# A change to a kernel

A Trainium2 kernel in Tile for eight cores. Each change is traced through the code before it is run; then its result is given, and at the end why.

## The inputs

From the reference program:

~~~python
kernel_name = 'mk_adaln_d1_jaxref_r8_b87bcb'
_drawn_inputs = setup_float32
def setup_float32(seed: int=0):
    np.random.seed(seed)
    _w = jnp.asarray
    def _L0_attn_setup():
        import jax, jax.numpy as jnp
        import numpy as np
        NHEAD = 8
        ATTN_EPS = 1e-06
        LN_EPS = 1e-05
        def _layernorm(y, g, b):
            mu = jnp.mean(y, axis=-1, keepdims=True)
            var = jnp.var(y, axis=-1, keepdims=True)
            return (y - mu) * jax.lax.rsqrt(var + LN_EPS) * g + b
        key = jax.random.key(0)
        ks = jax.random.split(key, 6)
        B, L, D = (2, 1024, 128)
        s = 1.0 / np.sqrt(D)
        return {'x': jax.random.normal(ks[0], (B, L, D), jnp.float32), 'Wq': jax.random.normal(ks[1], (D, D), jnp.float32) * s, 'Wm': jax.random.normal(ks[2], (D, D), jnp.float32) * s, 'W1': jax.random.normal(ks[3], (D, 2 * D), jnp.float32) * s, 'W2': jax.random.normal(ks[4], (2 * D, D), jnp.float32) * (1.0 / np.sqrt(2 * D)), 'g1': jnp.ones((D,), jnp.float32), 'b1': jnp.zeros((D,), jnp.float32), 'g2': jnp.ones((D,), jnp.float32), 'b2': jnp.zeros((D,), jnp.float32)}
    _L0_attn_in = _L0_attn_setup()
    def _L0_ffn_setup():
        import jax, jax.numpy as jnp
        import numpy as np
        key = jax.random.key(0)
        k0, k1, k2, k3 = jax.random.split(key, 4)
        B, S, D, F, E = (8, 256, 128, 256, 8)
        x = jax.random.normal(k0, (B, S, D), dtype=jnp.float32)
        Wg = jax.random.normal(k1, (D, E), dtype=jnp.float32) * 0.02
        W1 = jax.random.normal(k2, (E, D, F), dtype=jnp.float32) * 0.02
        W2 = jax.random.normal(k3, (E, F, D), dtype=jnp.float32) * 0.02
        return {'x': x, 'Wg': Wg, 'W1': W1, 'W2': W2}
    _L0_ffn_in = _L0_ffn_setup()
    _L0_c = _w((lambda *s: np.random.randn(*s).astype(np.float32) * 0.05)(2, 128))
    _L0_wmod = _w((lambda *s: np.random.randn(*s).astype(np.float32) * 0.05)(128, 6 * 128) * 128 ** (-0.5))
    _d = {'L0_attn_x': _L0_attn_in['x'], 'L0_attn_Wq': _L0_attn_in['Wq'], 'L0_attn_Wm': _L0_attn_in['Wm'], 'L0_attn_W1': _L0_attn_in['W1'], 'L0_attn_W2': _L0_attn_in['W2'], 'L0_attn_g1': _L0_attn_in['g1'], 'L0_attn_b1': _L0_attn_in['b1'], 'L0_attn_g2': _L0_attn_in['g2'], 'L0_attn_b2': _L0_attn_in['b2'], 'L0_ffn_Wg': _L0_ffn_in['Wg'], 'L0_ffn_W1': _L0_ffn_in['W1'], 'L0_ffn_W2': _L0_ffn_in['W2'], 'L0_c': _L0_c, 'L0_wmod': _L0_wmod}
    _x0 = _d['L0_attn_x']
    _d['L0_attn_x'] = jax.random.normal(jax.random.fold_in(jax.random.key(0), 1), (2, 2048, 128), dtype=_x0.dtype)
    del _x0
    return _d
def setup_float32(seed=0):
    import zlib
    import numpy as np
    out = dict(_drawn_inputs(seed))
    spreads = {'L0_attn_g1': (1.0, 0.2),
     'L0_attn_b1': (0.0, 0.334),
     'L0_attn_g2': (1.0, 0.2),
     'L0_attn_b2': (0.0, 0.332)}
    factors = {'L0_ffn_Wg': 8.0, 'L0_ffn_W1': 8.0, 'L0_ffn_W2': 8.0}
    for name, (base, spread) in spreads.items():
        noise = np.random.default_rng([zlib.crc32(name.encode()), seed]).standard_normal(out[name].shape)
        drawn = base * np.exp(spread * noise) if base else spread * noise
        out[name] = jnp.asarray(drawn.astype(out[name].dtype))
    for name, factor in factors.items():
        out[name] = (out[name] * factor).astype(out[name].dtype)
    return out
def setup_inputs():
    return {k: jnp.asarray(v).astype(jnp.bfloat16) for k, v in setup_float32(0).items()}
~~~

## The kernel

This version passes the check below.

~~~python
from contextlib import ExitStack
from concourse import mybir
from concourse.libnrt import PhysicalAddress, get_dma_mask_from_physical, logical_to_physical_core_id
F32 = mybir.dt.float32
BF16 = mybir.dt.bfloat16
F16 = mybir.dt.float16
I32 = mybir.dt.int32
I16 = mybir.dt.int16
ALU = mybir.AluOpType
ACT = mybir.ActivationFunctionType
AX = mybir.AxisListType
ENG = mybir.EngineType
GROUPS = [list(range(8))]
SC = 2.0 ** -11
def input_shard_spec():
    return {"L0_attn_x": (None, ("core_a", "core_b", "hbm"), None)}
def kernel(tc, ins, outs):
    nc = tc.nc
    ins = {k: v[tuple(slice(None) for _ in v.shape)] for k, v in ins.items()}
    out = outs[0][:, :, :]
    with (
        tc.sbuf_pool(name="cst", bufs=1) as cst,
        tc.sbuf_pool(name="wrk", bufs=1) as wrk,
        nc.allow_low_precision(reason="16-bit operands of matmuls"),
        tc.manual_schedule(engines={ENG.PE, ENG.DVE, ENG.Activation, ENG.Pool, ENG.SP}),
    ):
        body(tc, nc, ins, out, cst, wrk)
def body(tc, nc, ins, out, cst, wrk):
    V, A, G, PE, SP = nc.vector, nc.scalar, nc.gpsimd, nc.tensor, nc.sync
    def sb(shape, dt, name):
        return wrk.tile(shape, dt, name=name, tag=name)
    def ct(shape, dt, name):
        return cst.tile(shape, dt, name=name, tag=name)
    pools = [tc.psum_pool(name="pa", bufs=1)]
    pp = [pools[0].__enter__()]
    def ps(tag, shape, dt, name):
        return pp[0].tile(shape, dt, name=name, tag=tag)
    def mm(o, l, r, start=True, stop=True, **kw):
        return PE.matmul(o, l, r, start=start, stop=stop, skip_group_check=True, **kw)
    kv_all = sb([128, 8, 66], F16, "kv_all")
    key_all = sb([128, 8, 4], F32, "key_all")
    thr_all = sb([128, 8, 1], F32, "thr_all")
    o_all = [sb([128, 8, 256], BF16, "o_all%d" % b) for b in range(2)]
    stack = ExitStack()
    cc = stack.enter_context(tc.collective(replica_groups=GROUPS, shared_outs=[kv_all[:], key_all[:], thr_all[:], o_all[0][:], o_all[1][:]], sems=7))
    x = sb([128, 2, 2, 128], BF16, "x")
    SP.dma_start(out=x[:], in_=ins["L0_attn_x"].rearrange("b (p t) d -> p b t d", t=2))
    cT = sb([128, 2], BF16, "cT")
    A.dma_start(out=cT[:], in_=ins["L0_c"].rearrange("b d -> d b"))
    A.preload_act_table_set("natural_log_exp_and_others")
    wmod = sb([128, 768], BF16, "wmod")
    SP.dma_start(out=wmod[:], in_=ins["L0_wmod"])
    wq = sb([128, 128], BF16, "wq")
    SP.dma_start(out=wq[:], in_=ins["L0_attn_Wq"])
    wmw2 = sb([128, 3, 128], BF16, "wmw2")
    SP.dma_start(out=wmw2[:, 0, :], in_=ins["L0_attn_Wm"])
    SP.dma_start(out=wmw2[:, 1:3, :], in_=ins["L0_attn_W2"].rearrange("(p k) d -> p k d", k=2))
    w1 = sb([128, 256], BF16, "w1")
    SP.dma_start(out=w1[:], in_=ins["L0_attn_W1"])
    gbc = sb([128, 4], BF16, "gbc")
    for i, n in enumerate(["g1", "g2", "b1", "b2"]):
        SP.dma_start(out=gbc[:, i:i + 1], in_=ins["L0_attn_" + n].rearrange("(d o) -> d o", o=1))
    wg = sb([128, 8], BF16, "wg")
    SP.dma_start(out=wg[:], in_=ins["L0_ffn_Wg"])
    wf1 = sb([128, 8, 256], BF16, "wf1")
    SP.dma_start(out=wf1[:], in_=ins["L0_ffn_W1"].rearrange("e d f -> d e f"))
    wf2 = sb([128, 8, 2, 128], BF16, "wf2")
    SP.dma_start(out=wf2[:], in_=ins["L0_ffn_W2"].rearrange("e (p k) d -> p e k d", k=2))
    ones = ct([128, 512], F16, "ones")
    V.memset(ones[:, 0:128], 1.0)
    V.memset(ones[:, 128:512], 1.0)
    epsL = ct([128, 1], F32, "epsL")
    V.memset(epsL[:], 1e-6 * SC)
    onesD = ct([128, 1], F16, "onesD")
    V.memset(onesD[:], 1.0 / 128)
    vt = sb([128, 4, 4, 33], F16, "vt")
    V.memset(vt[:, :, :, 32:33], 1.0)
    c1024 = ct([32, 128], BF16, "c1024")
    V.memset(c1024[:], 1024.0)
    c64 = ct([32, 128], BF16, "c64")
    V.memset(c64[:], 64.0)
    oneb = ct([32, 128], BF16, "oneb")
    V.memset(oneb[:], 1.0)
    eps = ct([128, 1], F32, "eps")
    V.memset(eps[:], 1e-5)
    neg1 = ct([128, 1], F32, "neg1")
    V.memset(neg1[:], -1.0)
    pos1 = ct([128, 1], F32, "pos1")
    V.memset(pos1[:], 1.0)
    ident = ct([128, 128], F16, "ident")
    G.affine_select(ident[:], ones[:, 0:128], [[-1, 128]], ALU.is_equal, 0.0, base=0, channel_multiplier=1)
    identb = ct([128, 128], BF16, "identb")
    G.tensor_copy(identb[:], ident[:])
    cmat = ct([128, 128], F16, "cmat")
    identE = ct([128, 128, 8], F16, "identE")
    maskh = ct([128, 8], F16, "maskh")
    mtmp = ct([128, 8], F16, "mtmp")
    G.affine_select(mtmp[:], ones[:, 0:8], [[-16, 8]], ALU.is_ge, 0.0, base=0, channel_multiplier=1)
    G.affine_select(maskh[:], mtmp[:], [[16, 8]], ALU.is_ge, 0.0, base=15, channel_multiplier=-1)
    mask = ct([128, 8, 16], F16, "mask")
    maskf = mask[:].rearrange("p h v -> p (h v)")
    G.tensor_copy(mask[:], maskh[:].unsqueeze(2).to_broadcast([128, 8, 16]))
    iot = ct([128, 32, 4], BF16, "iot")
    G.iota(iot[:], [[1, 32], [0, 4]], base=0, channel_multiplier=0, allow_small_or_imprecise_dtypes=True)
    L2 = ct([128, 2, 32], F16, "L2")
    l2t = ct([128, 2, 32], F16, "l2t")
    for i in range(2):
        G.affine_select(l2t[:, i, :], ones[:, 0:32], [[-4, 32]], ALU.is_ge, 0.0, base=-4 * i, channel_multiplier=1)
        G.affine_select(L2[:, i, :], l2t[:, i, :], [[4, 32]], ALU.is_ge, 0.0, base=3 + 4 * i, channel_multiplier=-1)
    L1 = ct([128, 32], F16, "L1")
    G.tensor_sub(L1[:], L2[:, 0, :], L2[:, 1, :])
    Lsh = L2[:, 1, :]
    bm = ct([128, 4], F16, "bm")
    V.reduce_max(bm[:], ident[:].rearrange("p (a j) -> p j a", j=4), axis=AX.X)
    tieC = ct([128, 8, 4], F32, "tieC")
    wscr, wtag = [None], ["B7"]
    def warm(n, cols=512):
        for _ in range(n):
            if wscr[0] is None:
                wscr[0] = ps(wtag[0], [128, 512], F32, "wscr")
            mm(wscr[0][:, 0:cols], ones[:, 0:128], ones[:, 0:cols])
    warm(3)
    qt = [ps("B%d" % (1 + b), [128, 256], F32, "qt%d" % b) for b in range(2)]
    qf = [ps("B%d" % (3 + b), [128, 256], F32, "qf%d" % b) for b in range(2)]
    for i in range(2):
        mm(qt[i][:], ones[:, 0:128], onesD[:].to_broadcast([128, 256]), stop=False)
        mm(qf[i][:], ones[:, 0:128], onesD[:].to_broadcast([128, 256]), stop=False)
    warm(2)
    st = sb([128, 4, 6], F32, "st")
    mv = sb([128, 4, 2], F32, "mv")
    ec = sb([128, 2], F32, "ec")
    rc = sb([128, 2], F32, "rc")
    sil = sb([128, 2], BF16, "sil")
    lnv = sb([128, 4], F32, "lnv")
    rstd1 = sb([128, 4], F32, "rstd1")
    xt = x[:].rearrange("p b t d -> p (b t) d")
    R128 = 128.0 ** 0.5
    m3 = sb([128, 1], F32, "m3")
    junk = sb([128, 128], F16, "junk")
    junk2 = sb([128, 128], F16, "junk2")
    A.activation(junk[:], xt[:, 3, :], ACT.Identity, scale=1.0 / (128.0 * R128), accum_out=m3[:])
    A.activation(ec[:], cT[:], ACT.Exp, scale=-1.0)
    A.activation(junk2[:], xt[:, 3, :], ACT.Square, bias=m3[:], scale=-1.0 / R128, accum_out=mv[:, 3, 1:2])
    A.activation(ec[:], ec[:], ACT.Identity, bias=pos1[:])
    for t in range(3):
        V.bn_stats(st[:, t, :], xt[:, t, :])
    for t in range(3):
        V.bn_aggr(mv[:, t, :], st[:, t, :])
    V.reciprocal(rc[:], ec[:])
    V.tensor_mul(sil[:], cT[:], rc[:])
    A.activation(lnv[:], mv[:, :, 1], ACT.Ln, bias=eps[:])
    A.activation(rstd1[:], lnv[:], ACT.Exp, scale=-0.5)
    modp = ps("B0", [128, 6, 2], F32, "modp")
    for j in range(6):
        mm(modp[:, j, :], wmod[:, j * 128:(j + 1) * 128], sil[:])
    warm(1, 256)
    mod = sb([128, 6, 2], F32, "mod")
    cab = sb([128, 2, 2], F32, "cab")
    nmr3 = sb([128, 1], F32, "nmr3")
    V.scalar_tensor_tensor(nmr3[:], m3[:], -R128, rstd1[:, 3:4], ALU.mult, ALU.mult)
    xn = sb([128, 4, 128], F16, "xn")
    xtp = [ps("B%d" % (5 + b), [128, 256], F16, "xtp%d" % b) for b in range(2)]
    V.tensor_scalar(xn[:, 0, :], xt[:, 0, :], mv[:, 0, 0:1], rstd1[:, 0:1], ALU.subtract, ALU.mult)
    A.activation(xn[:, 3, :], xt[:, 3, :], ACT.Identity, bias=nmr3[:], scale=rstd1[:, 3:4])
    V.tensor_scalar(xn[:, 1, :], xt[:, 1, :], mv[:, 1, 0:1], rstd1[:, 1:2], ALU.subtract, ALU.mult)
    V.tensor_scalar(xn[:, 2, :], xt[:, 2, :], mv[:, 2, 0:1], rstd1[:, 2:3], ALU.subtract, ALU.mult)
    V.tensor_copy(mod[:], modp[:])
    V.tensor_scalar_add(cab[:], modp[:, 1:5:3, :], 1.0)
    G.tensor_scalar(cmat[:], ident[:], -1.0 / 128, 1.0, ALU.add, ALU.mult)
    for t in range(4):
        PE.transpose(xtp[t // 2][:, (t % 2) * 128:(t % 2 + 1) * 128], xn[:, t, :], ident[:])
    hT = sb([128, 512], F16, "hT")
    h0, h1 = slice(0, 256), slice(256, 512)
    hb = [h0, h1]
    V.tensor_scalar(hT[:, h0], xtp[0][:], cab[:, 0, 0:1], mod[:, 0, 0:1], ALU.mult, ALU.add)
    A.activation(hT[:, h1], xtp[1][:], ACT.Identity, bias=mod[:, 0, 1:2], scale=cab[:, 0, 1:2])
    gg = mod[:, 2:6:3, :]
    sg = sb([128, 2, 2], F32, "sg")
    G.tensor_scalar(sg[:], gg, 0.0, 2.0, ALU.is_ge, ALU.mult)
    G.tensor_scalar(sg[:], sg[:], -1.0, 1.0, ALU.add, ALU.mult)
    gs = sb([128, 2, 2], F32, "gs")
    G.tensor_mul(gs[:], gg, sg[:])
    G.tensor_scalar(gs[:], gs[:], 0.25, 1.0, ALU.max, ALU.mult)
    G.tensor_mul(gs[:], gs[:], sg[:])
    bsum = sb([128, 1], F32, "bsum")
    G.tensor_add(bsum[:], gbc[:, 2:3], gbc[:, 3:4])
    gcol = sb([128, 5, 2], F16, "gcol")
    for i in range(2):
        G.tensor_mul(gcol[:, i, :], gs[:, 0, :], gbc[:, i:i + 1].to_broadcast([128, 2]))
    G.tensor_mul(gcol[:, 2, :], gs[:, 0, :], bsum[:].to_broadcast([128, 2]))
    G.tensor_copy(gcol[:, 3, :], gs[:, 1, :])
    for e in range(8):
        G.memset(tieC[:, e, :], 1.0 - e * 2.0 ** -20)
    G.tensor_copy(identE[:], ident[:].unsqueeze(2).to_broadcast([128, 128, 8]))
    for t in range(4):
        mm(qt[t // 2][:, (t % 2) * 128:(t % 2 + 1) * 128], hT[:, t * 128:(t + 1) * 128], wq[:], start=False)
    for b in range(2):
        mm(qf[b][:], wq[:], hT[:, hb[b]], start=False)
    wTp = ps("B5", [128, 3, 128], BF16, "wTp")
    for i in range(3):
        PE.transpose(wTp[:, i, :], wmw2[:, i, :], identb[:])
    warm(3)
    et = sb([128, 2, 512], F16, "et")
    kt = sb([128, 2, 512], F16, "kt")
    def vin(b):
        return vt[:, 2 * b:2 * b + 2, :, 0:32], qt[b][:].rearrange("p (t j v) -> p t j v", t=2, j=4)
    def feat(i, b):
        V.scalar_tensor_tensor(kt[:, i, hb[b]], et[:, i, hb[b]], 1.0, (qf if i else qt)[b][:], ALU.min, ALU.max)
    A.activation(et[:, 0, h0], qt[0][:], ACT.Exp, bias=neg1[:])
    A.activation(et[:, 0, h1], qt[1][:], ACT.Exp, bias=neg1[:])
    feat(0, 0)
    feat(0, 1)
    o, i = vin(0)
    A.activation(o, i, ACT.Identity, bias=neg1[:])
    o, i = vin(1)
    V.tensor_scalar_add(o, i, -1.0)
    kvp = ps("B0", [128, 2, 33], F32, "kvp")
    for b in range(2):
        for j in range(4):
            for t2 in range(2):
                t = b * 2 + t2
                mm(kvp[32 * j:32 * j + 32, b, :], kt[:, 0, t * 128 + 32 * j:t * 128 + 32 * j + 32], vt[:, t, j, :], start=(t2 == 0), stop=(t2 == 1), tile_position=(0, 32 * j))
    kv_mine = sb([128, 66], F16, "kv_mine")
    V.tensor_scalar_mul(kv_mine[:], kvp[:].rearrange("p b c -> p (b c)"), SC)
    cc.remote_dma_broadcast_einops(kv_all[:], kv_mine[:], remote_sem=cc.sems[0], repeat="R p f -> S p R f")
    cc.wait_inc(cc.sems[0], 16, acquire=[kv_all[:]])
    G.tensor_copy(gcol[:, 4, :], mod[:, 3, :])
    wgs = sb([128, 2, 8], F16, "wgs")
    G.tensor_mul(wgs[:], wg[:].unsqueeze(1).to_broadcast([128, 2, 8]), cab[:, 1, :].unsqueeze(2).to_broadcast([128, 2, 8]))
    wT = sb([128, 3, 128], BF16, "wT")
    A.copy(wT[:], wTp[:])
    A.activation(et[:, 1, h0], qf[0][:], ACT.Exp, bias=neg1[:])
    A.activation(et[:, 1, h1], qf[1][:], ACT.Exp, bias=neg1[:])
    dga = sb([128, 2, 128], F16, "dga")
    for b in range(2):
        V.tensor_scalar(dga[:, b, :], ident[:], gs[:, 0, b:b + 1], None, ALU.mult)
    feat(1, 0)
    QF = kt[:, 1, :]
    gbw = ps("B1", [128, 512], F32, "gbw")
    for i in range(2):
        for b in range(2):
            mm(gbw[:, (2 * i + b) * 128:(2 * i + b + 1) * 128], gcol[:, i, b:b + 1].to_broadcast([128, 128]), ident[:])
    gbq = ps("B0", [128, 2, 128], F32, "gbq")
    for b in range(2):
        mm(gbq[:, b, :], gcol[:, 3, b:b + 1].to_broadcast([128, 128]), ident[:])
    wp1 = ps("B6", [128, 384], F32, "wp1")
    mm(wp1[:, 0:256], wT[:, 0, :], w1[:])
    mm(wp1[:, 256:384], wT[:, 0, :], cmat[:])
    wm1c = sb([128, 384], F16, "wm1c")
    A.copy(wm1c[:], wp1[:])
    wp2 = ps("B5", [128, 2, 128], F32, "wp2")
    for k in range(2):
        mm(wp2[:, k, :], wT[:, 1 + k, :], cmat[:])
    warm(1)
    w2c = sb([128, 2, 128], F16, "w2c")
    A.copy(w2c[:], wp2[:])
    wmc = wm1c[:, 256:384]
    gbr = sb([128, 2, 128], F16, "gbr")
    V.tensor_copy(gbr[:], gbq[:])
    feat(1, 1)
    gbb = ps("B2", [128, 512], F32, "gbb")
    def gbb_mm(t):
        o = gbb[:, t * 128:(t + 1) * 128]
        mm(o, identb[:], xt[:, t, :], stop=False)
        mm(o, gcol[:, 2, t // 2:t // 2 + 1].to_broadcast([128, 128]), ident[:], start=False, stop=False)
        mm(o, hT[:, t * 128:(t + 1) * 128], dga[:, t // 2, :], start=False)
    for t in range(2):
        gbb_mm(t)
    base = sb([128, 4, 128], F32, "base")
    den = [ps("B%d" % (3 + b), [128, 256], F32, "den%d" % b) for b in range(2)]
    wf2g = sb([128, 2, 8, 2, 128], F16, "wf2g")
    for b in range(2):
        G.tensor_mul(wf2g[:, b].rearrange("p e k d -> p (e k) d"), wf2[:].rearrange("p e k d -> p (e k) d"), gbr[:, b, :].unsqueeze(1).to_broadcast([128, 16, 128]))
    wmg = sb([128, 2, 128], F16, "wmg")
    w2g = sb([128, 2, 2, 128], F16, "w2g")
    V.tensor_mul(wmg[:], wmc.unsqueeze(1).to_broadcast([128, 2, 128]), gbw[:, 0:256].rearrange("p (b d) -> p b d", b=2))
    def mkw2g(k):
        V.tensor_mul(w2g[:, k, :, :], w2c[:, k, :].unsqueeze(1).to_broadcast([128, 2, 128]), gbw[:, 256:512].rearrange("p (b d) -> p b d", b=2))
    kvs = ps("B0", [128, 2, 33], F32, "kvs")
    for r in range(8):
        mm(kvs[:].rearrange("p b c -> p (b c)"), ident[:], kv_all[:, r, :], start=(r == 0), stop=(r == 7))
    for t in range(2, 4):
        gbb_mm(t)
    wkv = sb([128, 2, 2, 128], F16, "wkv")
    mask4 = mask[:].rearrange("p (j h) v -> p j (h v)", j=4)
    msp = ps("B5", [128, 512], F32, "msp")
    for b in range(2):
        V.tensor_scalar(wkv[:, b, 0, :], maskf, kvs[:, b, 32:33], None, ALU.mult)
        mm(den[b][:], wkv[:, b, 0, :], QF[:, hb[b]])
    for b in range(2):
        V.tensor_mul(wkv[:, b, 1, :].rearrange("p (j c) -> p j c", j=4), kvs[:, b, 0:32].unsqueeze(1).to_broadcast([128, 4, 32]), mask4)
        mm(msp[:, hb[b]], wkv[:, b, 1, :], QF[:, hb[b]])
    lden = [ps("B%d" % (6 + b), [128, 256], F32, "lden%d" % b) for b in range(2)]
    zf = sb([128, 2, 256], F16, "zf")
    for b in range(2):
        A.activation(lden[b][:], den[b][:], ACT.Ln, bias=epsL[:])
    for b in range(2):
        A.activation(zf[:, b, :], lden[b][:], ACT.Exp, scale=-1.0)
    mkw2g(0)
    mkw2g(1)
    msgn = sb([128, 512], F16, "msgn")
    hid = sb([128, 2, 512], F16, "hid")
    fc0 = [ps("B%d" % (4 + 3 * b), [128, 256], F32, "fc0%d" % b) for b in range(2)]
    sq = sb([128, 2, 512], F16, "sq")
    rcon = ps("B0", [128, 4, 8], F32, "rcon")
    for b in range(2):
        mm(rcon[:, b, :], gcol[:, 4, b:b + 1].to_broadcast([128, 128]), wg[:])
    mm(rcon[:, 2:4, :].rearrange("p b e -> p (b e)"), cmat[:], wgs[:].rearrange("p b e -> p (b e)"))
    wgc = sb([128, 2, 8], F16, "wgc")
    lcon = sb([128, 2, 8], F32, "lcon")
    A.copy(wgc[:], rcon[:, 2:4, :])
    A.copy(lcon[:], rcon[:, 0:2, :])
    A.copy(base[:], gbb[:].rearrange("p (t d) -> p t d", t=4))
    for b in range(2):
        V.tensor_mul(msgn[:, hb[b]], msp[:, hb[b]], zf[:, b, :])
    hidp0 = ps("B6", [128, 2, 256], F32, "hidp0")
    hidp1 = [ps("B%d" % (3 - 2 * k), [128, 256], F32, "hidp1%d" % k) for k in range(2)]
    for k in range(2):
        mm(hidp0[:, k, :], wm1c[:, k:256:2], msgn[:, h0])
    mm(fc0[0][:], wmc, msgn[:, h0])
    for k in range(2):
        mm(hidp1[k][:], wm1c[:, k:256:2], msgn[:, h1])
    mm(fc0[1][:], wmc, msgn[:, h1])
    V.tensor_relu(hid[:, :, h0], hidp0[:])
    A.activation(sq[:, 0, h0], fc0[0][:], ACT.Square)
    V.tensor_relu(hid[:, 0, h1], hidp1[0][:])
    A.activation(hid[:, 1, h1], hidp1[1][:], ACT.Relu)
    A.activation(sq[:, 0, h1], fc0[1][:], ACT.Square)
    fc1 = [ps("B%d" % (5 + b), [128, 256], F32, "fc1%d" % b) for b in range(2)]
    mlp = ps("B3", [128, 4, 128], F32, "mlp")
    rr = sb([128, 2, 4], F32, "rr")
    lr = sb([128, 2, 4], F32, "lr")
    def var_mm(i):
        vp = ps("B0", [128, 4], F32, "vp%d" % i)
        for t in range(4):
            mm(vp[:, t:t + 1], sq[:, i, t * 128:(t + 1) * 128], onesD[:])
        return vp
    def var_ln(i, vp):
        A.activation(lr[:, i, :], vp[:], ACT.Ln, bias=eps[:])
    def var_exp(i):
        A.activation(rr[:, i, :], lr[:, i, :], ACT.Exp, scale=-0.5)
    def down(b):
        for k in range(2):
            mm(fc1[b][:], w2c[:, k, :], hid[:, k, hb[b]], start=(k == 0), stop=(k == 1))
    def mlp_mm(t):
        for k in range(2):
            mm(mlp[:, t, :], hid[:, k, t * 128:(t + 1) * 128], w2g[:, k, t // 2, :], start=(k == 0), stop=(k == 1))
    wscr[0] = None
    ym = ps("B2", [128, 4, 128], F32, "ym")
    def ym_mm(t):
        mm(ym[:, t, :], msgn[:, t * 128:(t + 1) * 128], wmg[:, t // 2, :])
    ym_mm(0)
    ym_mm(1)
    down(0)
    ym_mm(2)
    ym_mm(3)
    vp = var_mm(0)
    down(1)
    var_ln(0, vp)
    A.activation(sq[:, 1, h0], fc1[0][:], ACT.Square)
    var_exp(0)
    A.activation(sq[:, 1, h1], fc1[1][:], ACT.Square)
    for t in range(2):
        mlp_mm(t)
    vp = var_mm(1)
    var_ln(1, vp)
    var_exp(1)
    mlp_mm(2)
    mlp_mm(3)
    warm(3)
    x1a = sb([128, 4, 128], F32, "x1a")
    x1 = sb([128, 4, 128], F16, "x1")
    s2 = sb([128, 4], F32, "s2")
    q2 = sb([128, 4], F32, "q2")
    sqj = sb([128, 3, 128], F32, "sqj")
    st2 = sb([128, 6], F32, "st2")
    mv2 = sb([128, 2], F32, "mv2")
    mean2 = sb([128, 4], F32, "mean2")
    x1Tp = [ps("B%d" % (5 + b), [128, 256], F16, "x1Tp%d" % b) for b in range(2)]
    x1T = sb([128, 512], F16, "x1T")
    for t in range(4):
        V.scalar_tensor_tensor(x1a[:, t, :], ym[:, t, :], rr[:, 0, t:t + 1], base[:, t, :], ALU.mult, ALU.add)
    for t in range(4):
        V.scalar_tensor_tensor(x1[:, t, :], mlp[:, t, :], rr[:, 1, t:t + 1], x1a[:, t, :], ALU.mult, ALU.add, accum_out=s2[:, t:t + 1])
        PE.transpose(x1Tp[t // 2][:, (t % 2) * 128:(t % 2 + 1) * 128], x1[:, t, :], ident[:])
        if t < 3:
            A.activation(sqj[:, t, :], x1[:, t, :], ACT.Square, bias=s2[:, t:t + 1], scale=-128.0, accum_out=q2[:, t:t + 1])
        if t in (1, 2):
            warm(1)
    V.bn_stats(st2[:], x1[:, 3, :])
    V.tensor_copy(x1T[:, h0], x1Tp[0][:])
    V.bn_aggr(mv2[:], st2[:])
    V.tensor_scalar(q2[:, 3:4], mv2[:, 1:2], 2.0 ** 21, None, ALU.mult)
    V.tensor_copy(x1T[:, h1], x1Tp[1][:])
    V.tensor_scalar(mean2[:], s2[:], 1.0 / 128, None, ALU.mult)
    lgp = ps("B0", [128, 4, 8], F32, "lgp")
    for t in range(4):
        mm(lgp[:, t, :], x1T[:, t * 128:(t + 1) * 128], wgc[:, t // 2, :])
        if t == 1:
            warm(1)
    lnv2 = sb([128, 4], F32, "lnv2")
    r2 = sb([128, 4], F32, "r2")
    A.activation(lnv2[:], q2[:], ACT.Ln, bias=eps[:], scale=2.0 ** -21)
    A.activation(r2[:], lnv2[:], ACT.Exp, scale=-0.5)
    lg = sb([128, 4, 8], F32, "lg")
    nmr2 = sb([128, 4], F32, "nmr2")
    xn2 = sb([128, 4, 128], F16, "xn2")
    V.scalar_tensor_tensor(nmr2[:], mean2[:], -1.0, r2[:], ALU.mult, ALU.mult)
    for t in range(4):
        V.scalar_tensor_tensor(lg[:, t, :], lgp[:, t, :], r2[:, t:t + 1], lcon[:, t // 2, :], ALU.mult, ALU.add)
    G.tensor_scalar(xn2[:, 3, :], x1[:, 3, :], mean2[:, 3:4], r2[:, 3:4], ALU.subtract, ALU.mult)
    G.tensor_scalar(xn2[:, 0, :], x1[:, 0, :], mean2[:, 0:1], r2[:, 0:1], ALU.subtract, ALU.mult)
    A.activation(xn2[:, 2, :], x1[:, 2, :], ACT.Identity, bias=nmr2[:, 2:3], scale=r2[:, 2:3])
    A.activation(xn2[:, 1, :], x1[:, 1, :], ACT.Identity, bias=nmr2[:, 1:2], scale=r2[:, 1:2])
    mx = sb([128, 4], F32, "mx")
    V.reduce_max(mx[:], lg[:], axis=AX.X)
    V.tensor_sub(lg[:], lg[:], mx[:].unsqueeze(2).to_broadcast([128, 4, 8]))
    pe_ = sb([128, 4, 8], F32, "pe_")
    A.activation(pe_[:], lg[:], ACT.Exp)
    A.preload_act_table_set("gelu_and_others")
    warm(4)
    pools[0].__exit__(None, None, None)
    pools[0] = tc.psum_pool(name="pb", bufs=1, reuse_waits="tile")
    pp[0] = pools[0].__enter__()
    xtp2 = [ps("H%d" % b, [128, 256], F16, "xtq%d" % b) for b in range(2)]
    for t in (2, 3, 1, 0):
        PE.transpose(xtp2[t // 2][:, (t % 2) * 128:(t % 2 + 1) * 128], xn2[:, t, :], ident[:])
    h2T = sb([128, 512], F16, "h2T")
    sm = sb([128, 4], F32, "sm")
    V.tensor_scalar(h2T[:, h1], xtp2[1][:], cab[:, 1, 1:2], mod[:, 3, 1:2], ALU.mult, ALU.add)
    V.reduce_sum(sm[:], pe_[:], axis=AX.X)
    V.reciprocal(sm[:], sm[:])
    p = sb([128, 8, 4], F32, "p")
    V.tensor_mul(p[:].rearrange("p e t -> p t e"), pe_[:], sm[:].unsqueeze(2).to_broadcast([128, 4, 8]))
    V.tensor_scalar(h2T[:, h0], xtp2[0][:], cab[:, 1, 0:1], mod[:, 3, 0:1], ALU.mult, ALU.add)
    cc.remote_dma_broadcast_einops(key_all[:], p[:], remote_sem=cc.sems[1], rearrange="R p S f -> S p R f")
    cc.wait_inc(cc.sems[1], 16, acquire=[key_all[:]])
    pc = sb([128, 8, 4], F32, "pc")
    G.tensor_mul(pc[:], p[:], tieC[:])
    hs = sb([128, 8, 4, 128], F16, "hs")
    gls, zps, hps = {}, {}, {}
    def unit(u):
        return 1 - u // 4, 2 * (u % 4)
    def ffn1(u, i):
        b, e = unit(u)
        if i == 0:
            zps[u] = ps("Z%d" % (u % 2), [128, 2, 2, 256], F32, "zp%d" % u)
        for k in range(2):
            mm(zps[u][:, i, k, :], wf1[:, e + i, k:256:2], h2T[:, hb[b]])
        if i == 1:
            gls[u] = sb([128, 2, 2, 256], F16, "gl%d" % u)
            A.activation(gls[u][:], zps[u][:], ACT.Gelu)
    def ffn2(u, i):
        b, e = unit(u)
        if i == 0:
            hps[u] = ps("H%d" % (u % 3), [128, 2, 2, 128], F32, "hp%d" % u)
        for t in range(2):
            for k in range(2):
                mm(hps[u][:, i, t, :], gls[u][:, i, k, t * 128:(t + 1) * 128], wf2g[:, b, e + i, k, :], start=(k == 0), stop=(k == 1))
    def evac(u, eng, half=None):
        b, e = unit(u)
        es = slice(0, 2) if half is None else slice(half, half + 1)
        o = hs[:, e:e + 2, 2 * b:2 * b + 2, :][:, es]
        if eng is A:
            A.copy(o, hps[u][:, es])
        else:
            V.tensor_copy(o, hps[u][:, es])
    bits = key_all[:].rearrange("p r t -> p (r t)").bitcast(I32)
    dig = sb([128, 2, 2, 32], I32, "dig")
    k1i = sb([128, 32], I32, "k1i")
    k64 = sb([128, 32], F32, "k64")
    dg = [sb([128, 2, 32], BF16, "dg%d" % i) for i in range(2)]
    hi16 = key_all[:].rearrange("p r t -> p (r t)").bitcast(I16)[:, 1:64:2]
    dig1 = sb([128, 2, 32], I16, "dig1")
    def digits1():
        for i in range(2):
            V.tensor_scalar(dig1[:, i, :], hi16, 9 - 5 * i, 31, ALU.logical_shift_right, ALU.bitwise_and)
        dg[0] = dig1
    def digits2pre():
        for i in range(2):
            V.tensor_scalar(dig[:, 1, i, :], bits, 15 - 5 * i, 31, ALU.logical_shift_right, ALU.bitwise_and)
        V.tensor_scalar(k1i[:], bits, 20, None, ALU.logical_shift_right)
        V.tensor_scalar(k64[:], k1i[:], 64.0, 64.0, ALU.mult, ALU.add)
    ge = [[sb([128, 8, 128], BF16, "ge%d%d" % (i, j)) for j in range(2)] for i in range(2)]
    def compare(i, h):
        g = slice(4 * h, 4 * h + 4)
        for j in range(2):
            d = dg[i][:, j, :].rearrange("p (g j) -> p g j", j=4)[:, g, :]
            o = ge[i][j][:, g, :].rearrange("p g (a j) -> p g a j", j=4)
            V.tensor_tensor(o, d.unsqueeze(2).to_broadcast([128, 4, 32, 4]), iot[:].unsqueeze(1).to_broadcast([128, 4, 32, 4]), ALU.is_ge)
    cps = {}
    def count(i, h):
        if h == 0:
            cps[i] = ps("S", [128, 128], F32, "cp%d" % i)
        for g in range(4 * h, 4 * h + 4):
            mm(cps[i][:], ge[i][0][:, g, :], ge[i][1][:, g, :], start=(g == 0), stop=(g == 7))
    cnt = [sb([32, 1], BF16, "cnt%d" % i) for i in range(2)]
    cms = {}
    def fold1(i):
        cms[i] = sb([128, 32, 4], F16, "cm%d" % i)
        V.tensor_mul(cms[i][:], cps[i][:].rearrange("p (b j) -> p b j", j=4), bm[:].unsqueeze(1).to_broadcast([128, 32, 4]))
    def fold2(i):
        nn = ps("S", [32, 32], F32, "nn%d" % i)
        for j in range(4):
            mm(nn[:], L1[:], cms[i][:, :, j], start=(j == 0), stop=False)
            mm(nn[:], Lsh, cms[i][:, 0, j:j + 1].to_broadcast([128, 32]), start=False, stop=(j == 3))
        return nn
    def bump(i, nn):
        ind = sb([32, 32], F32, "ind%d" % i)
        V.tensor_scalar(ind[:], nn[:], 512.0, 0.0, ALU.is_ge, ALU.add, accum_out=cnt[i][:])
    ki = sb([128, 8, 4], I32, "ki")
    kf = sb([128, 8, 4], F32, "kf")
    V.tensor_scalar(ki[:], p[:].bitcast(I32), 10, None, ALU.logical_shift_right)
    V.tensor_copy(kf[:], ki[:])
    digits1()
    compare(0, 0)
    compare(0, 1)
    digits2pre()
    def both(f, u):
        f(u, 0)
        f(u, 1)
    both(ffn1, 0)
    both(ffn1, 1)
    both(ffn1, 2)
    count(0, 0)
    ffn2(0, 0)
    count(0, 1)
    fold1(0)
    both(ffn1, 3)
    nn = fold2(0)
    bump(0, nn)
    ffn2(0, 1)
    n64 = ps("S", [128, 1], F32, "n64")
    mm(n64[:], c64[:], cnt[0][:])
    V.scalar_tensor_tensor(dg[1][:], k64[:].unsqueeze(1).to_broadcast([128, 2, 32]), n64[:], dig[:, 1, :, :], ALU.subtract, ALU.add)
    compare(1, 0)
    compare(1, 1)
    evac(0, A)
    both(ffn1, 4)
    both(ffn2, 1)
    both(ffn2, 2)
    count(1, 0)
    ffn1(5, 0)
    count(1, 1)
    evac(1, V)
    evac(2, A)
    fold1(1)
    ffn1(5, 1)
    ffn2(3, 0)
    nn = fold2(1)
    bump(1, nn)
    ffn2(3, 1)
    thr = ps("S", [128, 1], F32, "thr")
    mm(thr[:], c1024[:], cnt[0][:], stop=False)
    mm(thr[:], oneb[:], cnt[1][:], start=False)
    thm = sb([128, 1], F32, "thm")
    V.tensor_scalar_add(thm[:], thr[:], -1025.0)
    cc.remote_dma_broadcast_einops(thr_all[:], thm[:], remote_sem=cc.sems[2], repeat="R p c -> S p R c")
    cc.wait_inc(cc.sems[2], 16, acquire=[thr_all[:]])
    evac(3, V)
    both(ffn1, 6)
    both(ffn1, 7)
    both(ffn2, 4)
    evac(4, A)
    both(ffn2, 5)
    both(ffn2, 6)
    score = sb([128, 8, 4], F32, "score")
    V.tensor_tensor(score[:], kf[:], thr_all[:].to_broadcast([128, 8, 4]), ALU.is_ge)
    V.scalar_tensor_tensor(score[:], score[:], 2.0 ** -100, pc[:], ALU.add, ALU.mult)
    sx = sb([128, 4], F32, "sx")
    V.reduce_max(sx[:], score[:].rearrange("p e t -> p t e"), axis=AX.X)
    V.tensor_tensor(score[:], score[:], sx[:].unsqueeze(1).to_broadcast([128, 8, 4]), ALU.is_equal)
    gate = sb([128, 4, 8], F16, "gate")
    V.tensor_mul(gate[:].rearrange("p t e -> p e t"), score[:], p[:])
    dgt = [sb([128, 128, 8], F16, "dgt%d" % t) for t in range(4)]
    def select(t):
        V.tensor_mul(dgt[t][:], identE[:], gate[:, t, :].unsqueeze(1).to_broadcast([128, 128, 8]))
    def combine(t):
        op = ps(["Z1", "H0", "S", "Z0"][t], [128, 128], F32, "op%d" % t)
        mm(op[:], ident[:], x1[:, t, :], stop=False)
        for e in range(8):
            mm(op[:], dgt[t][:, :, e], hs[:, e, t, :], start=False, stop=(e == 7))
        A.copy(o_all[t // 2][:, 0, (t % 2) * 128:(t % 2 + 1) * 128], op[:])
    for t in (2, 3, 0, 1):
        select(t)
    evac(5, A)
    combine(2)
    evac(6, A)
    combine(3)
    both(ffn2, 7)
    evac(7, A)
    combine(0)
    combine(1)
    for arm in tc.SwitchCoreId([ENG.Pool, ENG.SP], n=128):
        rank = arm.logical % 8
        root = logical_to_physical_core_id(arm.logical - rank, 0)
        if rank:
            to = PhysicalAddress.from_phys(root)
            mask = get_dma_mask_from_physical(arm.pa.phys, root)
            for t in (2, 3, 0, 1):
                d = slice((t % 2) * 128, (t % 2 + 1) * 128)
                cc.remote_dma(o_all[t // 2][:, rank, d], o_all[t // 2][:, 0, d], remote_sem=cc.sems[3 + 2 * (t // 2) + rank // 4], pid=to.pnc, routing_id=to.rid, dma_engine_mask=mask)
        else:
            for b in (1, 0):
                for h in range(2):
                    peers = [logical_to_physical_core_id(arm.logical + r, 0) for r in range(4 * h, 4 * h + 4) if r]
                    n = 2 * sum(get_dma_mask_from_physical(q, root).bit_count() for q in peers)
                    r = slice(4 * h, 4 * h + 4)
                    cc.wait_inc(cc.sems[3 + 2 * b + h], n, acquire=[o_all[b][:, r, :]])
                    SP.dma_start(out=out[b].rearrange("(r p t) d -> p r (t d)", r=8, t=2)[:, r, :], in_=o_all[b][:, r, :])
    pools[0].__exit__(None, None, None)
    stack.close()
~~~

## The check

Each version is built for the chip and then run in the instruction-level simulator with its race detector on. The run must end, and the outputs must be finite and agree with the reference within bounds. A version can fail by a data race, a semaphore race, a deadlock, NaN or inf, wrong values, a read of memory that it has not written, or a refusal by the build. The simulator fills memory that was never written with NaN and refuses most reads of bytes that still belong to an earlier tile. Tile gives a tile its slot at its first write; tiles of one tag take their slots in the order in which the code first writes them, while other ready work may be reordered; a deadlock over slots is found when the kernel is built.

## Change 1, to the kernel above

~~~diff
--- before.py
+++ after.py
@@ -55,6 +55,8 @@
     wmw2 = sb([128, 3, 128], BF16, "wmw2")
     SP.dma_start(out=wmw2[:, 0, :], in_=ins["L0_attn_Wm"])
     SP.dma_start(out=wmw2[:, 1:3, :], in_=ins["L0_attn_W2"].rearrange("(p k) d -> p k d", k=2))
+    wf2 = sb([128, 8, 2, 128], BF16, "wf2")
+    SP.dma_start(out=wf2[:], in_=ins["L0_ffn_W2"].rearrange("e (p k) d -> p e k d", k=2))
     w1 = sb([128, 256], BF16, "w1")
     SP.dma_start(out=w1[:], in_=ins["L0_attn_W1"])
     gbc = sb([128, 4], BF16, "gbc")
@@ -64,8 +66,6 @@
     SP.dma_start(out=wg[:], in_=ins["L0_ffn_Wg"])
     wf1 = sb([128, 8, 256], BF16, "wf1")
     SP.dma_start(out=wf1[:], in_=ins["L0_ffn_W1"].rearrange("e d f -> d e f"))
-    wf2 = sb([128, 8, 2, 128], BF16, "wf2")
-    SP.dma_start(out=wf2[:], in_=ins["L0_ffn_W2"].rearrange("e (p k) d -> p e k d", k=2))
     ones = ct([128, 512], F16, "ones")
     V.memset(ones[:, 0:128], 1.0)
     V.memset(ones[:, 128:512], 1.0)
@@ -189,31 +189,38 @@
         G.tensor_mul(gcol[:, i, :], gs[:, 0, :], gbc[:, i:i + 1].to_broadcast([128, 2]))
     G.tensor_mul(gcol[:, 2, :], gs[:, 0, :], bsum[:].to_broadcast([128, 2]))
     G.tensor_copy(gcol[:, 3, :], gs[:, 1, :])
+    dga = sb([128, 2, 128], F16, "dga")
+    for b in range(2):
+        G.tensor_scalar(dga[:, b, :], ident[:], gs[:, 0, b:b + 1], 1.0, ALU.mult, ALU.mult)
     for e in range(8):
         G.memset(tieC[:, e, :], 1.0 - e * 2.0 ** -20)
-    G.tensor_copy(identE[:], ident[:].unsqueeze(2).to_broadcast([128, 128, 8]))
-    for t in range(4):
-        mm(qt[t // 2][:, (t % 2) * 128:(t % 2 + 1) * 128], hT[:, t * 128:(t + 1) * 128], wq[:], start=False)
+    vq = [ps("B%d" % (7 * b), [128, 256], F32, "vq%d" % b) for b in range(2)]
+    for b in range(2):
+        for t in (2 * b, 2 * b + 1):
+            mm(qt[b][:, (t % 2) * 128:(t % 2 + 1) * 128], hT[:, t * 128:(t + 1) * 128], wq[:], start=False)
+        for t in (2 * b, 2 * b + 1):
+            mm(vq[b][:, (t % 2) * 128:(t % 2 + 1) * 128], hT[:, t * 128:(t + 1) * 128], wq[:])
     for b in range(2):
         mm(qf[b][:], wq[:], hT[:, hb[b]], start=False)
     wTp = ps("B5", [128, 3, 128], BF16, "wTp")
     for i in range(3):
         PE.transpose(wTp[:, i, :], wmw2[:, i, :], identb[:])
-    warm(3)
+    wscr[0], wtag[0] = None, "B6"
+    warm(2)
     et = sb([128, 2, 512], F16, "et")
     kt = sb([128, 2, 512], F16, "kt")
     def vin(b):
-        return vt[:, 2 * b:2 * b + 2, :, 0:32], qt[b][:].rearrange("p (t j v) -> p t j v", t=2, j=4)
+        return vt[:, 2 * b:2 * b + 2, :, 0:32], vq[b][:].rearrange("p (t j v) -> p t j v", t=2, j=4)
     def feat(i, b):
         V.scalar_tensor_tensor(kt[:, i, hb[b]], et[:, i, hb[b]], 1.0, (qf if i else qt)[b][:], ALU.min, ALU.max)
     A.activation(et[:, 0, h0], qt[0][:], ACT.Exp, bias=neg1[:])
     A.activation(et[:, 0, h1], qt[1][:], ACT.Exp, bias=neg1[:])
+    o, i = vin(0)
+    V.tensor_copy(o, i)
     feat(0, 0)
     feat(0, 1)
-    o, i = vin(0)
-    A.activation(o, i, ACT.Identity, bias=neg1[:])
     o, i = vin(1)
-    V.tensor_scalar_add(o, i, -1.0)
+    A.copy(o, i)
     kvp = ps("B0", [128, 2, 33], F32, "kvp")
     for b in range(2):
         for j in range(4):
@@ -228,12 +235,9 @@
     wgs = sb([128, 2, 8], F16, "wgs")
     G.tensor_mul(wgs[:], wg[:].unsqueeze(1).to_broadcast([128, 2, 8]), cab[:, 1, :].unsqueeze(2).to_broadcast([128, 2, 8]))
     wT = sb([128, 3, 128], BF16, "wT")
-    A.copy(wT[:], wTp[:])
     A.activation(et[:, 1, h0], qf[0][:], ACT.Exp, bias=neg1[:])
     A.activation(et[:, 1, h1], qf[1][:], ACT.Exp, bias=neg1[:])
-    dga = sb([128, 2, 128], F16, "dga")
-    for b in range(2):
-        V.tensor_scalar(dga[:, b, :], ident[:], gs[:, 0, b:b + 1], None, ALU.mult)
+    A.copy(wT[:], wTp[:])
     feat(1, 0)
     QF = kt[:, 1, :]
     gbw = ps("B1", [128, 512], F32, "gbw")
@@ -251,12 +255,13 @@
     wp2 = ps("B5", [128, 2, 128], F32, "wp2")
     for k in range(2):
         mm(wp2[:, k, :], wT[:, 1 + k, :], cmat[:])
+    wscr[0], wtag[0] = None, "B7"
     warm(1)
     w2c = sb([128, 2, 128], F16, "w2c")
     A.copy(w2c[:], wp2[:])
     wmc = wm1c[:, 256:384]
     gbr = sb([128, 2, 128], F16, "gbr")
-    V.tensor_copy(gbr[:], gbq[:])
+    A.copy(gbr[:], gbq[:])
     feat(1, 1)
     gbb = ps("B2", [128, 512], F32, "gbb")
     def gbb_mm(t):
@@ -273,7 +278,6 @@
         G.tensor_mul(wf2g[:, b].rearrange("p e k d -> p (e k) d"), wf2[:].rearrange("p e k d -> p (e k) d"), gbr[:, b, :].unsqueeze(1).to_broadcast([128, 16, 128]))
     wmg = sb([128, 2, 128], F16, "wmg")
     w2g = sb([128, 2, 2, 128], F16, "w2g")
-    V.tensor_mul(wmg[:], wmc.unsqueeze(1).to_broadcast([128, 2, 128]), gbw[:, 0:256].rearrange("p (b d) -> p b d", b=2))
     def mkw2g(k):
         V.tensor_mul(w2g[:, k, :, :], w2c[:, k, :].unsqueeze(1).to_broadcast([128, 2, 128]), gbw[:, 256:512].rearrange("p (b d) -> p b d", b=2))
     kvs = ps("B0", [128, 2, 33], F32, "kvs")
@@ -296,6 +300,7 @@
         A.activation(lden[b][:], den[b][:], ACT.Ln, bias=epsL[:])
     for b in range(2):
         A.activation(zf[:, b, :], lden[b][:], ACT.Exp, scale=-1.0)
+    V.tensor_mul(wmg[:], wmc.unsqueeze(1).to_broadcast([128, 2, 128]), gbw[:, 0:256].rearrange("p (b d) -> p b d", b=2))
     mkw2g(0)
     mkw2g(1)
     msgn = sb([128, 512], F16, "msgn")
@@ -375,12 +380,11 @@
     sqj = sb([128, 3, 128], F32, "sqj")
     st2 = sb([128, 6], F32, "st2")
     mv2 = sb([128, 2], F32, "mv2")
-    mean2 = sb([128, 4], F32, "mean2")
     x1Tp = [ps("B%d" % (5 + b), [128, 256], F16, "x1Tp%d" % b) for b in range(2)]
     x1T = sb([128, 512], F16, "x1T")
     for t in range(4):
         V.scalar_tensor_tensor(x1a[:, t, :], ym[:, t, :], rr[:, 0, t:t + 1], base[:, t, :], ALU.mult, ALU.add)
-    for t in range(4):
+    for t in (0, 3, 1, 2):
         V.scalar_tensor_tensor(x1[:, t, :], mlp[:, t, :], rr[:, 1, t:t + 1], x1a[:, t, :], ALU.mult, ALU.add, accum_out=s2[:, t:t + 1])
         PE.transpose(x1Tp[t // 2][:, (t % 2) * 128:(t % 2 + 1) * 128], x1[:, t, :], ident[:])
         if t < 3:
@@ -388,11 +392,10 @@
         if t in (1, 2):
             warm(1)
     V.bn_stats(st2[:], x1[:, 3, :])
-    V.tensor_copy(x1T[:, h0], x1Tp[0][:])
     V.bn_aggr(mv2[:], st2[:])
     V.tensor_scalar(q2[:, 3:4], mv2[:, 1:2], 2.0 ** 21, None, ALU.mult)
+    V.tensor_copy(x1T[:, h0], x1Tp[0][:])
     V.tensor_copy(x1T[:, h1], x1Tp[1][:])
-    V.tensor_scalar(mean2[:], s2[:], 1.0 / 128, None, ALU.mult)
     lgp = ps("B0", [128, 4, 8], F32, "lgp")
     for t in range(4):
         mm(lgp[:, t, :], x1T[:, t * 128:(t + 1) * 128], wgc[:, t // 2, :])
@@ -405,11 +408,11 @@
     lg = sb([128, 4, 8], F32, "lg")
     nmr2 = sb([128, 4], F32, "nmr2")
     xn2 = sb([128, 4, 128], F16, "xn2")
-    V.scalar_tensor_tensor(nmr2[:], mean2[:], -1.0, r2[:], ALU.mult, ALU.mult)
-    for t in range(4):
-        V.scalar_tensor_tensor(lg[:, t, :], lgp[:, t, :], r2[:, t:t + 1], lcon[:, t // 2, :], ALU.mult, ALU.add)
-    G.tensor_scalar(xn2[:, 3, :], x1[:, 3, :], mean2[:, 3:4], r2[:, 3:4], ALU.subtract, ALU.mult)
-    G.tensor_scalar(xn2[:, 0, :], x1[:, 0, :], mean2[:, 0:1], r2[:, 0:1], ALU.subtract, ALU.mult)
+    V.scalar_tensor_tensor(nmr2[:], s2[:], -1.0 / 128, r2[:], ALU.mult, ALU.mult)
+    V.tensor_mul(lg[:], lgp[:], r2[:].unsqueeze(2).to_broadcast([128, 4, 8]))
+    V.tensor_add(lg[:].rearrange("p (b t) e -> p b t e", b=2), lg[:].rearrange("p (b t) e -> p b t e", b=2), lcon[:].unsqueeze(2).to_broadcast([128, 2, 2, 8]))
+    G.tensor_scalar(xn2[:, 3, :], x1[:, 3, :], r2[:, 3:4], nmr2[:, 3:4], ALU.mult, ALU.add)
+    G.tensor_scalar(xn2[:, 0, :], x1[:, 0, :], r2[:, 0:1], nmr2[:, 0:1], ALU.mult, ALU.add)
     A.activation(xn2[:, 2, :], x1[:, 2, :], ACT.Identity, bias=nmr2[:, 2:3], scale=r2[:, 2:3])
     A.activation(xn2[:, 1, :], x1[:, 1, :], ACT.Identity, bias=nmr2[:, 1:2], scale=r2[:, 1:2])
     mx = sb([128, 4], F32, "mx")
@@ -437,6 +440,7 @@
     cc.wait_inc(cc.sems[1], 16, acquire=[key_all[:]])
     pc = sb([128, 8, 4], F32, "pc")
     G.tensor_mul(pc[:], p[:], tieC[:])
+    G.tensor_copy(identE[:], ident[:].unsqueeze(2).to_broadcast([128, 128, 8]))
     hs = sb([128, 8, 4, 128], F16, "hs")
     gls, zps, hps = {}, {}, {}
     def unit(u):
~~~

### Trace

1. Hunks, in order.
   - `wf2` and its DMA move ahead of `w1`, still on SP.
   - `dga` moves from V to G, just after `gcol[:, 3, :]`. `identE` leaves this spot.
   - New PSUM tiles `vq0` (tag B0) and `vq1` (B7) hold `hT.T @ wq`; the `qt` loop is nested by b.
   - `wscr` restarts on tag B6 with two warms instead of three.
   - `vin` reads `vq` rather than `qt`; half 0 goes to V, half 1 to A, both plain copies.
   - `A.copy(wT)` comes after two Exps.
   - `wscr` restarts on B7 before `warm(1)`; the `gbr` copy goes to A; the `wmg` multiply moves behind the `zf` Exps.
   - `x1` loop order becomes (0, 3, 1, 2); `x1T` h0 copy moves; `mean2` is dropped.
   - `nmr2` is formed from `s2`; `lg` becomes a multiply and an add; `xn2` 3 and 0 use `r2`, `nmr2`.
   - `identE` is filled on G after `pc`.

2. `wf2` is a [128, 8, 2, 128] BF16 tile loaded once. Its only reader is the `wf2g` multiply on G, far below the new and the old place. The load's shape and source are the same.

3. `dga` on G: `G.tensor_scalar(dga[:, b, :], ident[:], gs[:, 0, b:b + 1], 1.0, ALU.mult, ALU.mult)`. All operands are SBUF, so the Trainium skill's PSUM page, which bars GpSimd from PSUM, is not touched. `gs` was finished by `G.tensor_mul(gs[:], gs[:], sg[:])` earlier, and `ident` by the `affine_select`. G-to-G reads stay within the same partitions, and Tile orders them. The product equals ident·gs, as before. The reader is `gbb_mm` on PE, written later.

4. Does the new B0 tile collide? Writers by tag B0 in code order: `modp`, `vq0`, `kvp`, `gbq`, `kvs`, `rcon`. `modp`'s last readers are `V.tensor_copy(mod[:], modp[:])` and `V.tensor_scalar_add(cab[:], ...)`, both written before the first `vq0` matmul, which itself needs `hT`, which needs `cab` and `mod`. `vq0` is read by `V.tensor_copy(o, i)`, written before `kvp`'s first matmul. No B0 tile is touched after its successor's first write.

5. B7: old `wscr` (last used at `warm(1, 256)`), `vq1`, new `wscr`, `lden1`, `fc01`, then `wscr` again. Would a later warm touch the old `wscr` after `vq1` took the bank? The next call after `vq1` is preceded by `wscr[0], wtag[0] = None, "B6"`, so it takes a fresh tile there. That closes the question for B7.

6. B6: `xtp1`, the new `wscr`, `wp1`, `lden0`, `hidp0`, `fc11`, `x1Tp1`. `xtp1` is read by the A activation into `hT[:, h1]`, written before. `wscr` on B6 gets two matmuls and no reader. `wp1` follows, and the following `warm(1)` has been redirected by `wscr[0], wtag[0] = None, "B7"`, after `A.copy(o, i)` read `vq1`. So no warm touches B6 once `wp1` owns it. `wtag` ends as "B7", so the later `wscr[0] = None` before `ym` gives B7 as in the old code, after `fc01`'s Square read it. There are no new tags, and no B tag exceeds one bank: 512 F32 is 2048 bytes.

7. Accumulation flags. `qt[b]` was opened over all 256 columns with value 128·(1/128) = 1, then `start=False` adds q. For b=0: t=0 and t=1 go into B1, then `vq0` columns 0:128 and 128:256 into B0, each with `start=True`. The second start clears B0's written-bits, but neither half accumulates later, and the data stay. `vq1` in B7 is the same. The starts hit banks B0 and B7, not B1–B4, so the open `qt` and `qf` groups keep their bits.

8. Values. `qt` holds q+1, so `feat` is max(min(exp(q), 1), q+1). `vt` formerly took (q+1)−1; now it takes q itself. Shapes: `vt[:, 2b:2b+2, :, 0:32]` is [128, 2, 4, 32], and `vq[b]` rearranged with t=2, j=4 gives v=32: equal. Column 32 still holds the memset 1.0. Each copy reads one PSUM operand.

9. `A.copy(wT)` still precedes every `wT` matmul in code order, and `wTp` (B5) is read before `wp2` claims B5. `A.copy(gbr[:], gbq[:])` reads PSUM on ScalarE, which is allowed; `wf2g` on G follows, and `kvs` reuses B0 afterwards.

10. `wmg` reads `gbw` (B1). The next B1 tile is `hidp1[1]`, tag "B%d" % (3 − 2) = B1, written after `mkw2g(1)`. The moved multiply sits just before `mkw2g(0)`, also a `gbw` reader. Its consumer `ym_mm` is later still. `wm1c` is complete by then.

11. The x1 loop. t=0: `x1Tp0` columns 0:128 in B5. t=3: `x1Tp1` columns 128:256 in B6, no Square. t=1: B5 columns 128:256, Square, warm. t=2: B6 columns 0:128, Square, warm. A 2-byte transpose clears bits yet overwrites only its own columns, which are unit-step and even in count. `q2` columns 0, 1, 2 come from A; column 3 comes from `mv2` times 2^21. Both `x1T` copies come after all four transposes. All four `s2` columns are written before `nmr2`.

12. Is `mean2` read anywhere now? Its former readers were `nmr2` and the two G lines, all rewritten. `nmr2` = −(s2/128)·r2, and x1·r2 + nmr2 = (x1 − mean)·r2, as the A lines for t=1, 2 already compute. G reads `nmr2` after V writes it, through Tile's dependency.

13. `lg`: `lgp` [128, 4, 8] times `r2` broadcast to [128, 4, 8] has one PSUM input. The add views `lg` as [128, 2, 2, 8], with `lcon` [128, 2, 1, 8] broadcast over t. Element (b, t) is tile 2b+t and takes `lcon[:, b]`, matching `lcon[:, t // 2, :]`. The in-place output covers exactly the input, so each element is read at the address where it is written. Operations and order of rounding keep the same formula.

14. `identE` on G after `pc`: `ident` lives in the bufs=1 constant pool. The first reader is `select(2)` on V, after `gate`. G has nothing before that copy which depends on `select`, so no cycle arises. The later threshold broadcast only follows it. No semaphore count or wait is altered.

15. Weighing. No fault was found. The riskiest new access is `vq1` on B7, shared with the warm scratch; it closes with the reset to "B6" before `warm(2)` and the return to "B7" after `A.copy(o, i)`. Remaining doubt is in unseen builder checks, such as a reused tile name under another tag. The forecast is that it should pass.

Verdict before the run: it passes the check (chance of passing: 90 in 100).

### Result

The version passed the check.

## Why change 1 passed

A near version deadlocked:

~~~text
concourse.bass_interp.DeadlockException: Deadlock detected!
Tile wp1_340 (needed by I-341, InstMatmult from kernel.py::39) is waiting for a slot of tag 'B6' of pool 'pa' (bufs=1); all of that tag's slots are held by wscr_292.
If the tiles on a line above must be live at the same time, raise bufs= for their tag or give some of them another tag.
Core 0, ins I-342, InstMatmult from kernel.py::39 deadlocked waiting for instruction I-341, InstMatmult from kernel.py::39 to start in instruction I-342
Core 0, ins I-344, InstTensorCopy from kernel.py::254 deadlocked waiting for instruction I-342, InstMatmult from kernel.py::39 to complete in instruction I-344
[cut]
~~~

From that version to this one:

~~~diff
--- before.py
+++ after.py
@@ -256,4 +256,5 @@
     for k in range(2):
         mm(wp2[:, k, :], wT[:, 1 + k, :], cmat[:])
+    wscr[0], wtag[0] = None, "B7"
     warm(1)
     w2c = sb([128, 2, 128], F16, "w2c")
~~~

One place that breaks easily is tag B6, which has one slot (`bufs=1`). The change puts warm scratch there with `wscr[0], wtag[0] = None, "B6"` and `warm(2)`. `wp1` takes B6 next, and a `warm(1)` comes after `wp1`'s first matmul. `warm` makes a new tile only when `wscr[0]` is None, so without a reset that `warm(1)` writes the old B6 scratch again. The scratch then stays live past the point where `wp1` needs its slot.

The line `wscr[0], wtag[0] = None, "B7"` before that `warm(1)` prevents this. The B6 scratch ends with `warm(2)`, and the later warm opens a fresh tile on B7, where `vq1`'s only reader, `A.copy(o, i)`, has already been written.

The near version differs by that line alone. Its message says `wp1_340` waits for tag 'B6' and all slots are held by `wscr_292`; I-342, a matmul, waits for I-341, the matmul that needs the slot. `tc.manual_schedule` lists `ENG.PE`, so PE's instructions keep their written order, and the late warm, written after the `wp1` matmuls, sits behind the stalled one (the message does not name the warm). Tile releases a slot only after every access of the tile in it, and the message shows this slot still held.

On a chip. No chip run of this version is shown, and a pass in the simulator leaves that open.

The trace in hindsight. The forecast was right. Step 6 decided it: it names `wp1` following `wscr` on B6 and quotes the redirecting line, and the near version confirms exactly that line. Step 5 covers the same kind of reset for B7, the one to `"B6"`.

Step 4 is false in one list: "`modp`, `vq0`, `kvp`, `gbq`, `kvs`, `rcon`" is given as the B0 writers in code order, but `vp0`, `vp1` and `lgp` also carry B0 after `rcon`. They do not alter the finding.

Step 15's doubt about "a reused tile name under another tag" is settled: the name `wscr` is used on B7 and on B6, and the version passed.

To carry over. When a shared scratch tile is moved to another single-slot tag, find every later use of its cached handle and check that the handle is reset before the next tile of that tag is first written, or at least before any use written after that.
